# A change to a kernel

A Trainium2 kernel in raw Bass. Each change is traced through the code before it is run; then its result is given, and at the end why.

## The inputs

From the reference program:

~~~python
kernel_name = 'mk_xattn_ffn_d4_seqx_r8_612d60'
~~~

The reference program's inputs, by name, type and shape:

~~~text
x: float32 [8, 128, 128]
ctx_1024: float32 [8, 128, 128]
L0_xattn_wq_w: float32 [128, 128]
L0_xattn_wq_b: float32 [128]
L0_xattn_wk_w: float32 [128, 128]
L0_xattn_wk_b: float32 [128]
L0_xattn_wv_w: float32 [128, 128]
L0_xattn_wv_b: float32 [128]
L0_xattn_wo_w: float32 [128, 128]
L0_xattn_wo_b: float32 [128]
L0_ffn_Wg: float32 [128, 8]
L0_ffn_gamma: float32 [8, 128]
L0_ffn_beta: float32 [8, 128]
L0_ffn_W1: float32 [8, 128, 512]
L0_ffn_b1: float32 [8, 512]
L0_ffn_W2: float32 [8, 512, 128]
L0_ffn_b2: float32 [8, 128]
L1_xattn_Wk: float32 [128, 128]
L1_xattn_bk: float32 [128]
L1_xattn_Wv: float32 [128, 128]
L1_xattn_bv: float32 [128]
L1_xattn_Wq: float32 [16, 128, 128]
L1_xattn_bq: float32 [16, 128]
L1_xattn_Wo: float32 [2048, 128]
L1_xattn_bo: float32 [128]
L1_xattn_Wg: float32 [128, 512]
L1_xattn_bg: float32 [512]
L1_xattn_Wl: float32 [128, 512]
L1_xattn_bl: float32 [512]
L1_xattn_Wm: float32 [512, 128]
L1_xattn_bm: float32 [128]
L1_xattn_g1: float32 [128]
L1_xattn_b1: float32 [128]
L1_xattn_g2: float32 [128]
L1_xattn_b2: float32 [128]
L1_ffn_Wg: float32 [128, 16]
L1_ffn_bg: float32 [16]
L1_ffn_bias: float32 [16]
L1_ffn_W1: float32 [16, 128, 256]
L1_ffn_b1: float32 [16, 256]
L1_ffn_W2: float32 [16, 256, 128]
L1_ffn_b2: float32 [16, 128]
L2_xattn_Wq: float32 [128, 128]
L2_xattn_bq: float32 [128]
L2_xattn_Wk: float32 [128, 128]
L2_xattn_bk: float32 [128]
L2_xattn_Wv: float32 [128, 128]
L2_xattn_bv: float32 [128]
L2_xattn_Wo: float32 [128, 128]
L2_xattn_bo: float32 [128]
L2_ffn_router_w: float32 [8, 128]
L2_ffn_w_gate: float32 [8, 128, 512]
L2_ffn_w_up: float32 [8, 128, 512]
L2_ffn_w_down: float32 [8, 512, 128]
L3_xattn_w_sim: float32 [384]
L3_xattn_b_sim: float32 [1]
L3_xattn_W_qv: float32 [512, 128]
L3_xattn_b_qv: float32 [128]
L3_ffn_router_w: float32 [8, 128]
L3_ffn_router_b: float32 [8]
L3_ffn_w1: float32 [8, 128, 512]
L3_ffn_b1: float32 [8, 512]
L3_ffn_w2: float32 [8, 512, 128]
L3_ffn_b2: float32 [8, 128]
L3_ffn_gamma: float32 [128]
L3_ffn_beta: float32 [128]
~~~

## The kernel

This version passes the check below. Parts that the changes do not touch are left out, as marked.

~~~python
import concourse.bass as bass
from concourse import mybir
from contextlib import ExitStack
NB, P, D = 8, 128, 128
T = NB * P
H = 16
DH = D // H
E0, F0 = 8, 512
E1, F1 = 16, 256
E2, F2 = 8, 512
F3 = 512
FM = 512
# ... lines 13 to 17 left out
    at = 0
# ... lines 19 to 22 left out
_place(COLS, [("bq0", 1), ("bk0", 1), ("gamma0", E0), ("beta0", E0 + 1), ("b1_0", E0 * F0 // P),
              ("bk1", 1), ("bq1", H), ("bg1", FM // P), ("bl1", FM // P), ("b1_1", E1 * F1 // P),
              ("bq2", 1), ("bk2", 1), ("w1s", 1), ("w2s", 1), ("w3s", 1), ("b1_3", F3 // P)])
_place(ROWS, [("bv0", D), ("bo0", D), ("bv1", D), ("bo1", D), ("bm1", D), ("g1", D), ("be1", D),
# ... lines 27 to 37 left out
def pipelined(eng, order, groups, iterations, close):
    for stage, n, back in stages(order, groups, True, False):
        stage(0, n)
    close()
    if iterations > 1:
        with eng.Fori(1, iterations) as it:
            for stage, n, back in stages(order, groups, True, True):
                stage(it - back, n)
            close()
    for stage, n, back in stages(order, groups, False, True):
        stage(iterations - 1, n)
    close()
class Steps:
    def __init__(self, eng, sem):
        self.eng, self.sem, self.n = eng, sem, 0
# ... lines 53 to 55 left out
    def close(self):
# ... lines 57 to 60 left out
def build(nc, x_in, ctx_in, ctxT_in, cols_in, rows_in, sq_in, w0_in, w1q_in, w1o_in, w1m_in, w1_in,
# ... lines 62 to 69 left out
    with ctx:
        def sb(name, shape, dt=F32):
            return ctx.enter_context(nc.sbuf_tensor(name, shape, dt))
        def sem(name):
            return ctx.enter_context(nc.semaphore(name))
# ... lines 75 to 80 left out
        iv = sb("values_ctx", [P, NB, D])
        mv = sb("values_state", [P, NB, D])
        xm = iv
# ... lines 84 to 91 left out
        scratch = sb("scratch", [P, 10, 512])
        hT_all = sb("hidden", [P, 2, 4, 512])
        def part(at, **sizes):
            return scratch[:, at:at + 2, :].rearrange("p a (h t) -> p a h t", **sizes)
# ... lines 96 to 105 left out
        qmk = part(2, t=P)
        mva = part(4, t=D)
        heads = part(6, t=D)
        y_wide = scratch[:, 8, :]
        hT = hT_all
        normed = scratch[:, 4:8, :].rearrange("p (s a) t -> p s (a t)", s=2)
# ... lines 112 to 117 left out
        cw_wide = scratch[:, 0:4, :].rearrange("p (s a) t -> p s (a t)", s=2)
# ... lines 119 to 133 left out
        def head_part(pair, h):
            return pair[h // 8][:, h % 8 * D:(h % 8 + 1) * D]
        def head_group(raw, k):
            return raw[:, 8 * k:8 * k + 8, :].rearrange("p h d -> p (h d)")
# ... lines 138 to 144 stand in the diff
        mean_var = sb("mean_var", [P, NB, 2])
        var_eps = sb("var_eps", [P, NB])
        rstd = sb("rstd", [P, NB])
        neg_max = sb("neg_max", [P, 8, 4])
        neg_max8 = neg_max[:, :, :].rearrange("p (n a) i -> p n (a i)", a=2)
        UNITS = 2 * NB
# ... lines 151 to 156 stand in the diff
        self_arg = sb("self_arg", [P, 2, 4])
        self_exp = sb("self_exp", [P, 2, 4])
        self_w = sb("self_weight", [P, 2, 4])
        ranked = sb("ranked", [P, P + 8])
# ... lines 161 to 180 left out
        def col(name, i=0, n=1):
            at = COLS[name][0] + i
            return cols[:, bass.ds(at, n)] if not isinstance(at, int) else cols[:, at:at + n]
# ... lines 184 to 198 left out
        bank = [banks[i // 2][:, i % 2, :] for i in range(8)]
# ... lines 200 to 217 left out
        dve_steps = sem("dve_steps")
# ... lines 219 to 248 left out
        keptT_done = sem("keptT_done")
        v_kept_ready = sem("v_kept_ready")
        y_attn_done = sem("y_attn_done")
# ... lines 252 to 257 stand in the diff
        wide_probsT_ready = sem("wide_probsT_ready")
        qmk_ready = sem("qmk_ready")
        self_w_ready = sem("self_w_ready")
        mva_ready = sem("mva_ready")
# ... lines 262 to 264 left out
        headsT_ready = sem("headsT_ready")
# ... lines 266 to 342 left out
        class FFN:
            def __init__(self, experts, width, gated, first, bias, up_bias):
                self.E, self.FC, self.gated = experts, width // P, gated
                self.first, self.bias, self.up_bias = first, bias, up_bias
# ... lines 347 to 367 left out
        class Experts(FFN):
            def __init__(self, experts, width, gated, first, bias, before, cw_rows):
                super().__init__(experts, width, gated, first, bias, None)
# ... lines 371 to 429 left out
        def halves(eng, order, f, close, between={}, before_last=None, after_first=None):
# ... lines 431 to 535 left out
        def _(pool):
            st = Steps(pool, pool_steps)
            pool.memset(ident[:, :], 0.0).then_inc(st.sem, st.one())
            pool.memset(head_mask[:, :], 1.0).then_inc(st.sem, st.one())
            pool.memset(neg_half[:, :], -0.5).then_inc(st.sem, st.one())
            pool.memset(ones[:, :], 1.0).then_inc(st.sem, st.one())
# ... lines 542 to 689 left out
            def mlp_rows():
                pool.wait_ge(rows_wanted, 1)
                pool.sem_inc(rows_wanted, -1)
                pool.tensor_tensor(mv[:, :, :], xm[:, :, :], row_b("bm1"), ALU.add).then_inc(rows_added, 1)
                pool.tensor_tensor(x[:, :, :], x[:, :, :], row_b("be2"), ALU.add).then_inc(rows_added, 1)
# ... lines 695 to 703 left out
            def wide_attention():
                def self_products(it, n):
                    if n % 16 == 0:
                        pool.wait_ge(keys_ready, 3 + n // 16)
                    pool.wait_ge(qh_ready, n + 1)
                    tok = slice(n // 16 * 512, n // 16 * 512 + 512)
                    pool.tensor_tensor(scratch[:, 2 + n % 2, :], scratch[:, n % 2, :], qT[:, tok], ALU.mult)\
# ... lines 711 to 719 left out
                def add_row(it, n):
                    four = slice(0, 4) if n == 9 else slice(4, 8)
                    pool.tensor_tensor(xn[:, four, :], xn[:, four, :],
                                       row("bo1")[:, None, :].broadcast_to([P, 4, D]), ALU.add)\
# ... lines 724 to 742 left out
                pipelined(pool, [(lambda it, n: inverse_roots((0,)), (15,), 12), (self_values, range(32), 4),
# ... lines 744 to 748 left out
                          32, 1, st.close)
# ... lines 750 to 761 left out
            pool.memset(scratch[:, 8:10, :], 0.0).then_inc(st.sem, st.one())
# ... lines 763 to 777 left out
        def _(act):
            st = Steps(act, act_steps)
            def evacuate_transposed(dst, also=(), split=False, at=0):
                for half in range(2):
# ... lines 782 to 784 left out
                    act.activation(dst[:, tokens], bank[at + half][:, :], ACT.Copy).then_inc(st.sem, st.one())
                    if split:
                        act.activation(in_hi[:, 0, tokens], bank[at + half][:, :], ACT.Copy)\
# ... lines 788 to 794 left out
                st.close()
            def enter_halves(f, begun=False):
                def take(half):
# ... lines 798 to 801 left out
                    act.activation(in_hi[:, 0, tokens], source, ACT.Copy).then_inc(st.sem, st.one())
                    act.activation(xnT[:, tokens], source, ACT.Copy).then_inc(st.sem, st.one())
# ... lines 804 to 809 left out
            def enter_narrow(prune):
                for half in range(2):
                    tokens = slice(half * 512, (half + 1) * 512)
                    act.wait_ge(keys_projected, 2 * prune + half + 1)
                    act.activation(in_hi[:, 0, tokens], bank[2 + half][:, :], ACT.Identity,
                                   bias=col("bk2" if prune else "bk0")).then_inc(keys_rounded, 1)
                for half in range(2):
# ... lines 817 to 819 left out
                    act.activation(xnT[:, tokens], bank[half][:, :], ACT.Copy).then_inc(feat_ready, 1)
            def narrow_attention(prune):
                def exps(it, n):
                    act.wait_ge(neg_max_ready[prune], n + 1)
                    for i in range(8):
                        h = 8 * (n % 2) + i
                        act.activation(prob[:, n // 2 % 2, h, :], b8(n % (2 if prune else 3))[:, i, :], ACT.Exp,
                                       bias=neg_max8[:, n % 4, i:i + 1],
                                       accum_out=z[:, n // 2 % 2, h:h + 1]).then_inc(exps_done[prune], 1)
                def copy_first(it, n):
                    act.wait_ge(first_turned[prune], n + 1)
                    h = 8 * (n % 2)
                    act.activation(probT_all[n // 4 % 2][:, n // 2 % 2, h:h + 4, :], b4(6), ACT.Copy)\
                        .then_inc(first_copied[prune], 1)
                if prune:
                    pipelined(act, [(exps, range(UNITS), 1), (copy_first, range(UNITS), 2)], UNITS, 1, st.close)
                else:
                    pipelined(act, [(exps, range(UNITS), 1)], UNITS, 1, st.close)
            def round_heads():
                act.wait_ge(w1_attn_loaded, 32)
                for raw, hi in ((wq1, wq_hi), (wo1, wo_hi)):
                    for k in range(2):
                        act.activation(hi[k], head_group(raw, k), ACT.Copy).then_inc(attn_rounded, 1)
            def evacuate_context_keys():
                for half in range(2):
                    act.wait_ge(projected_act, half + 1)
                    act.activation(kT[:, half * 512:(half + 1) * 512], bank[2 + half][:, :], ACT.Identity,
                                   bias=col("bk1")).then_inc(keys_ready, 1)
            def evacuate_state_keys(it, half):
                act.wait_ge(projected_act, half + 3)
                act.activation(qT[:, half * 512:(half + 1) * 512], bank[2 + half][:, :], ACT.Identity,
                               bias=col("bk1")).then_inc(keys_ready, 1)
            def take_tokens(it, half):
# ... lines 853 to 855 left out
                act.activation(xnT[:, tokens], bank[4 + half][:, :], ACT.Copy).then_inc(feat_ready, 1)
                act.activation(in_hi[:, 0, tokens], bank[4 + half][:, :], ACT.Copy)\
                    .then_inc(input_hi_ready, 1)
            def wide_attention():
                def copy_probsT(it, n):
                    act.wait_ge(wide_probsT_done, n + 1)
                    act.activation(probT[:, 0, 4 * (n % 2):4 * (n % 2) + 4, :], b4(3), ACT.Copy)\
                        .then_inc(wide_probsT_ready, 1)
# ... lines 864 to 869 stand in the diff
                def exps(it, n):
                    act.wait_ge(wide_max_ready, n + 1)
                    for i in range(4):
                        act.activation(prob[:, 0, 4 * (n % 2) + i, :], b4(1 + n % 2)[:, i, :],
                                       ACT.Exp, bias=neg_max[:, n % 8, i:i + 1], scale=SC1,
                                       accum_out=z[:, 0, 4 * (n % 2) + i:4 * (n % 2) + i + 1])\
                            .then_inc(wide_probs_ready, 1)
                    act.activation(self_exp[:, n % 2, :], self_arg[:, n % 2, :], ACT.Exp)\
# ... lines 878 to 886 stand in the diff
                act.activation(gap_exp[:, :], gap[:, :], ACT.Exp).then_inc(gap_exp_ready, 1)
            def ffn(f, enter=True, begun=False):
                tokens_in = enter_halves(f, begun) if enter else None
                def hidden(i, n):
                    half, e = n % 2, 2 * i + n // 2
                    for fc in range(f.FC):
# ... lines 893 to 896 left out
                        kw = {"bias": col(f.bias, e * f.FC + fc)} if f.bias else {}
# ... lines 898 to 902 left out
                halves(act, order, f, st.close, {2: router_exp} if f.E > 1 else {})
            def mixed(f):
                tokens_in = enter_halves(f)
                def first_layer(s, fc):
# ... lines 907 to 910 left out
                    kw = {"bias": col(f.bias, e * f.FC + fc)} if f.bias else {}
                    act.activation(h_full[:, j, :], bank[f.hidden_bank(s, fc)][:, :], f.first, **kw)\
                        .then_inc(first_ready, 1)
                def high_part(s, fc):
                    j = f.slot(s, fc)
                    act.wait_ge(weighted_ready, f.weighted_count(s, fc))
                    if f.gated:
                        act.activation(h_hi[:, j, :], bank[f.up_bank(s, fc)][:, :], ACT.Copy).then_inc(hi_ready, 1)
# ... lines 919 to 925 left out
                def round_first(e):
# ... lines 927 to 930 left out
                    act.activation(w_hi[:, e % 2, n], w_in[:, n], ACT.Copy).then_inc(w1_rounded, 1)
                def round_second(e):
# ... lines 933 to 937 left out
                    act.activation(w2_hi[:, e % 2, n], w_out[:, e % 2, n], ACT.Copy).then_inc(w2_rounded, 1)
                def copy_weights():
                    for half in range(2):
                        act.wait_ge(cw_turned, f.at["turned"] + half + 1)
                        act.activation(cwT[0:f.E, half * 512:(half + 1) * 512],
                                       bank[f.turned[half]][0:f.E, :], ACT.Copy).then_inc(cw_rows_ready, 1)
# ... lines 944 to 976 left out
                for half in range(2):
                    act.wait_ge(outputs_done, f.outputs_count(f.steps - 2 + half))
                    act.activation(y_feat[:, 4 * half:4 * half + 4, :], b4(f.sums[half]), ACT.Copy)\
# ... lines 980 to 983 left out
            for dst, half, at, done in ((xnT, 0, 4, feat_ready), (kT, 0, 6, feat_ready_dve),
# ... lines 985 to 987 left out
                act.activation(dst[:, half * 512:(half + 1) * 512], bank[at][:, :], ACT.Copy).then_inc(done, 1)
# ... lines 989 to 991 left out
            take_tokens(0, 0)
            evacuate_state_keys(0, 0)
# ... lines 994 to 1001 left out
            for g in range(2):
                act.wait_ge(x3_neg, 1)
                act.sem_inc(x3_neg, -1)
                for i in range(4):
                    b = 4 * g + i
                    act.activation(prob[:, 0, b, :], b4(g)[:, i, :], ACT.Exp,
                                   bias=neg_max[:, g, i:i + 1], accum_out=z[:, 0, b:b + 1])\
# ... lines 1009 to 1013 left out
            act.activation(batt2[:, :], batt[:, :], ACT.Exp, bias=bstat[:, 0:1],
# ... lines 1015 to 1019 left out
        def _(pe):
            def mm(o, l, rh, start=True, stop=True, **kw):
                return pe.matmul(o, l, rh, start=start, stop=stop, **kw)
            def transpose_half(half, src, at):
                pe.wait_ge(norm_tok_ready, 1)
                pe.sem_inc(norm_tok_ready, -1)
                for i in range(4):
                    t = pe.transpose(b4(at)[:, i, :], src[:, 4 * half + i, :], ident[:, :])
# ... lines 1028 to 1031 left out
            def project(weight, src, at, halves=(0, 1), done=projected):
                for half in halves:
                    mm(bank[at + half][:, :], weight, src[:, half * 512:(half + 1) * 512])\
                        .then_inc(done, 1)
            def project_tok(weight, src, at, halves=(0, 1)):
                for b in range(4 * halves[0], 4 * halves[-1] + 4):
                    m = mm(b4(at + b // 4)[:, b % 4, :], src[:, b * P:(b + 1) * P], weight)
                    if b % 4 == 3:
                        m.then_inc(projected, 1)
            def split_products(o, left, right, start, stop):
                mm(o, left(LOW), right(HIGH), start=start, stop=False)
                mm(o, left(HIGH), right(LOW), start=False, stop=False)
                return mm(o, left(HIGH), right(HIGH), start=False, stop=stop)
            def attention_output(prune, weight, half, at):
                pe.wait_ge(out_copied[prune], (2 if prune else 4) * (half + 1))
                for i in range(4):
                    b = 4 * half + i
                    m = mm(b4(at)[:, i, :], attT[:, b * P:(b + 1) * P], weight)
                m.then_inc(y_attn_done, 1)
            def narrow_attention(prune):
# ... lines 1052 to 1054 left out
                def scores(it, n):
# ... lines 1056 to 1065 left out
                    for left, right in ((q_b_lo, k_mask_hi), (q_b_hi, k_mask_lo), (q_b_hi, k_mask_hi)):
                        for g in range(2):
                            p = slice(32 * (2 * (n % 2) + g), 32 * (2 * (n % 2) + g) + 32)
                            m = mm(banks[n % slots][:, g, :], left[p, at, :],
# ... lines 1070 to 1072 left out
                def turn(it, n):
# ... lines 1074 to 1078 left out
                    for part, done in ((0, first_turned), (1, second_turned)):
# ... lines 1080 to 1083 left out
                        for i in range(4):
                            t = pe.transpose(b4(6 + part)[:, i, :],
                                             prob[:, n // 2 % 2, 8 * (n % 2) + 4 * part + i, :], ident[:, :])
                        t.then_inc(done[prune], 1)
                def head_outputs(o, source, turned, at):
                    for i in range(4):
                        for j in range(4):
                            h = 4 * j + i
                            m = mm(o[32 * j:32 * j + 32, :], source[:, at, h, :], turned[:, at, h, :],
                                   start=(i == 0), stop=(i == 3))
                    return m
                def values(it, n):
# ... lines 1096 to 1099 left out
                    pe.transpose(bank[7][:, 256:256 + P],
                                 r_wide[:, n // 2 % 4, :, :].rearrange("p h d -> p (h d)"), ident[:, :])
                    head_outputs(bank[7][:, 0:P], v_wide, probT_all[0], at).then_inc(out_done[prune], 1)
                def column_sums(it, n):
# ... lines 1104 to 1108 left out
                    for i in range(8):
                        own = slice(32 * (i % 4), 32 * (i % 4) + 32)
                        m = mm(bank[4 + n // 4 % 2][own, 0:P], inverse_column(n, i),
# ... lines 1112 to 1114 left out
                def turn_kept(it, n):
                    pe.wait_ge(kept_ready, n // 4 + 1)
                    pe.transpose(bank[4 + n // 4 % 2][:, P:2 * P], kept[:, :], ident[:, :])\
                        .then_inc(keptT_done, 1)
                def values_kept(it, n):
# ... lines 1120 to 1124 left out
                    for at in range(2):
                        pe.transpose(out_bank[:, at * P:at * P + P],
                                     r_wide[:, n // 4 % 2 * 2 + at, :, :].rearrange("p h d -> p (h d)"), ident[:, :])
# ... lines 1128 to 1139 left out
                if prune:
                    pipelined(pe, [(scores, range(UNITS), 0), (rest_queries, (0,), 0),
                                   (turn_kept, last, 4), (turn, range(UNITS), 2),
# ... lines 1143 to 1145 left out
                else:
                    pipelined(pe, [(scores, range(UNITS), 0), (rest_queries, (0,), 0),
                                   (values, range(1, UNITS, 2), 3), (turn, range(UNITS), 2),
                                   (first_output, (0,), 17)], UNITS, 1, lambda: None)
            def wide_attention():
                def queries(it, n):
                    h, tokens = n % 16, slice(n // 16 * 512, n // 16 * 512 + 512)
                    if n % 16 == 0:
                        pe.wait_ge(input_ready, 1)
                        pe.sem_inc(input_ready, -1)
                    if n == 0:
                        pe.wait_ge(attn_split, 1)
                    elif n == 8:
                        pe.wait_ge(attn_split, 3)
                    split_products(bank[0][:, :], lambda part: head_part((wq_lo, wq_hi)[part], h),
                                   lambda part: (in_lo, in_hi)[part][:, 0, tokens], True, True)\
                        .then_inc(heads_q_done, 1)
                def turn_state(it, n):
                    transpose_half(1, xn, 5)
                def state_rest(it, n):
                    pe.wait_ge(feat_ready, 1)
                    pe.sem_inc(feat_ready, -1)
                    project(w("wk1"), xnT, 2, (1,), projected_act)
# ... lines 1169 to 1182 stand in the diff
                        b = n // 16 * 4 + i
                        mm(b4(1 + n % 2)[:, i, :], qh[:, n % 2, i, :], kT[:, b * P:(b + 1) * P])
                def turn(it, n):
                    pe.wait_ge(wide_probs_ready, 5 * (n + 1))
                    if n == 20:
                        pe.wait_ge(y_read, 1)
                    for i in range(4):
                        t = pe.transpose(b4(3)[:, i, :], prob[:, 0, 4 * (n % 2) + i, :], ident[:, :])
                    t.then_inc(wide_probsT_done, 1)
                def values(it, n):
                    if n == 0:
                        pe.wait_ge(state_values_ready, 2)
                    pe.wait_ge(wide_probsT_ready, n + 1)
                    for i in range(4):
                        m = mm(b4(4)[:, i, :], probT[:, 0, 4 * (n % 2) + i, :], iv[:, n // 16 * 4 + i, :])
# ... lines 1198 to 1203 stand in the diff
                def output(it, n):
                    h = n % 16
                    if n == 0:
                        pe.wait_ge(attn_split, 2)
# ... lines 1208 to 1211 left out
                    pe.wait_ge(headsT_ready, n + 1)
# ... lines 1213 to 1217 left out
                def turn_sums(it, n):
                    pe.wait_ge(y_copied, 1 + n // 16)
                    for i in range(4):
                        t = pe.transpose(b4(3)[:, i, :], y_wide[:, i * P:(i + 1) * P], ident[:, :])
                    t.then_inc(y_turned, 1)
# ... lines 1223 to 1232 stand in the diff
                m.then_inc(router_done, 1)
            def turn_weights(experts):
                pe.wait_ge(cw_ready, 1)
                pe.sem_inc(cw_ready, -1)
# ... lines 1237 to 1240 left out
                for b in range(NB):
                    t = pe.transpose(b4(4 + b // 4)[0:experts, b % 4, :], cw[:, b, 0:experts], ident[:, :])
                t.then_inc(cwT_done, 1)
            def bias_products(b2, experts):
# ... lines 1245 to 1249 left out
                for b in range(NB):
                    m = mm(b4(4 + b // 4)[:, b % 4, :], cwT[0:experts, b * P:(b + 1) * P], b2[0:experts, :])
                m.then_inc(bias_done, 1)
            def ffn(f, b2=None, source=None, router=None):
# ... lines 1254 to 1284 left out
                def output(i, n):
# ... lines 1286 to 1293 left out
                    for t in range(4):
                        tokens = slice(t * P, (t + 1) * P)
                        for fc in range(f.FC):
                            m = mm(b4(f.output_bank(n))[:, t, :], hT[:, half, fc, tokens], f.w2(sub, fc),
# ... lines 1298 to 1308 left out
                if f.gated:
                    hidden(0, 0)
                    transpose_half(1, source, f.entry_bank(1))
                    output(0, 0)
                    hidden(0, 1)
                    routing()
                    output(0, 1)
                    return
                if f.E == 1:
# ... lines 1318 to 1320 left out
                    output(0, 0)
                    hidden(0, 1)
                    routing()
                    output(0, 1)
                    return
                halves(pe, [(hidden, range(4), 0), (output, range(4), 1)], f, lambda: None, {0: routing},
# ... lines 1327 to 1331 left out
            def mixed(f, b2, source, router):
# ... lines 1333 to 1373 left out
                def turn_weights():
# ... lines 1375 to 1378 left out
                    for half in range(2):
                        if f.gated and half == 1:
                            pe.wait_ge(outputs_read, f.read_count(0))
                        for i in range(4):
                            t = pe.transpose(b4(f.turned[half])[0:f.E, i, :], cw[:, 4 * half + i, 0:f.E],
                                             ident[:, :])
                        t.then_inc(cw_turned, 1)
                def plain_output(s):
# ... lines 1387 to 1400 left out
                    for t in range(4):
                        for fc in range(f.FC):
                            m = mm(b4(f.plain_banks[s])[:, t, :], h_full[:, f.slot(s, fc), t * P:(t + 1) * P],
                                   f.w2(sub, fc), start=(fc == 0), stop=(fc == f.FC - 1))
                    m.then_inc(outputs_done, 1)
                def output(s):
# ... lines 1407 to 1513 left out
            pe.transpose(bank[3][0:NB, 0:P], m_sim[:, :], ident[:, :]).then_inc(x3_mT, 1)
# ... lines 1515 to 1532 left out
            pe.transpose(bank[3][:, 256:256 + NB], batt[:, :], ident[0:NB, 0:NB]).then_inc(x3_bT, 1)
# ... lines 1534 to 1545 left out
        def _(dve):
            st = Steps(dve, dve_steps)
            def norm_stats(half, src, eps):
# ... lines 1549 to 1557 left out
                dve.tensor_scalar(var_eps[:, four], mean_var[:, four, 1], eps, None, ALU.add)\
# ... lines 1559 to 1561 left out
            def norm_apply(half, src, dst, give=None, gamma=None, shift=None, meanwhile=None):
# ... lines 1563 to 1573 left out
                for b in batches:
                    if gamma:
                        dve.scalar_tensor_tensor(dst[:, b, :], src[:, b, :], rstd[:, b:b + 1], shift(b),
                                                 ALU.mult, ALU.add).then_inc(st.sem, st.one())
# ... lines 1578 to 1591 left out
            def add_row_to_x(name):
                dve.tensor_tensor(x[:, :, :], x[:, :, :], row_b(name), ALU.add).then_inc(st.sem, st.one())
# ... lines 1594 to 1596 left out
            def copy_queries(prune, half):
                dve.wait_ge(projected, 1)
                dve.sem_inc(projected, -1)
                dve.tensor_scalar(qT[:, half * 512:(half + 1) * 512], bank[6 + half][:, :],
                                  col("bq2" if prune else "bq0"), SC0, ALU.add, ALU.mult)\
                    .then_inc(queries_ready, 1)
            def split_keys(prune):
                for half in range(2):
                    tokens = slice(half * 512, (half + 1) * 512)
                    dve.wait_ge(keys_rounded, 2 * prune + half + 1)
                    dve.scalar_tensor_tensor(in_lo[:, 0, tokens], bank[2 + half][:, :],
                                             col("bk2" if prune else "bk0"), in_hi[:, 0, tokens],
                                             ALU.add, ALU.subtract).then_inc(keys_split, 1)
            def copy_values(dst, at, bias, done=None):
                for half in range(2):
                    dve.wait_ge(projected, 1)
                    dve.sem_inc(projected, -1)
                    token, count = (done, 1) if done else (st.sem, st.one())
                    dve.tensor_tensor(dst[:, 4 * half:4 * half + 4, :], b4(at + half),
                                      row(bias)[:, None, :].broadcast_to([P, 4, D]), ALU.add)\
                        .then_inc(token, count)
            def attention_output(half, at):
# ... lines 1619 to 1624 left out
                dve.tensor_tensor(part, part, b4(at), ALU.add).then_inc(st.sem, st.one())
                norm_stats(half, x, 1e-5)
            def narrow_attention(prune):
                def maxima(it, n):
# ... lines 1629 to 1651 left out
                def scale_out(it, n):
                    dve.wait_ge(out_done[prune], n // 2 + 1)
                    at = n // 2 % 2
                    dve.tensor_copy(out_copy[:, at, :], bank[7][:, 0:P]).then_inc(st.sem, st.one())
                    dve.wait_ge(st.sem, st.n)
                    dve.tensor_tensor(attT[:, n // 2 * P:n // 2 * P + P], out_copy[:, at, :],
                                      bank[7][:, 256:256 + P], ALU.mult).then_inc(out_copied[prune], 1)
                def scale_kept(it, n):
                    dve.wait_ge(out_done[prune], n // 4 + 1)
                    out_bank = bank[4 + n // 4 % 2]
                    both = out_copy[:, :, :].rearrange("p b t -> p (b t)")
# ... lines 1663 to 1704 left out
                st.close()
                last = range(3, UNITS, 4)
                if prune:
                    pipelined(dve, [(pad, (0,), 0), (inverse_sums, range(UNITS), 2), (maxima, range(UNITS), 0),
# ... lines 1709 to 1711 left out
                                    (rank_second, last, 3)], UNITS, 1, st.close)
                else:
                    pipelined(dve, [(inverse_sums, range(UNITS), 2), (maxima, range(UNITS), 0),
                                    (rest_queries, (0,), 0), (scale_out, range(1, UNITS, 2), 3),
                                    (copy_both, range(UNITS), 2), (first_output, (0,), 17)], UNITS, 1, st.close)
# ... lines 1717 to 1726 stand in the diff
                        dve.sem_inc(projected, -1)
                        dve.tensor_tensor(mv[:, 4 * half:4 * half + 4, :], b4(4 + half),
                                          row("bv1")[:, None, :].broadcast_to([P, 4, D]), ALU.add)\
                            .then_inc(state_values_ready, 1)
                def second_tokens(it, n):
                    split_input(1)
                def low_headsT(it, n):
                    dve.wait_ge(headsT_hi_ready, n + 1)
                    dve.tensor_tensor(headsT_lo[:, n % 2, :], bank[5][:, :], headsT_hi32[:, n % 2, :],
# ... lines 1736 to 1742 stand in the diff
                    dve.tensor_tensor(m, m, own, ALU.max).then_inc(st.sem, st.one())
                    dve.wait_ge(st.sem, st.n)
                    dve.tensor_scalar(neg_max[:, n % 8, :], m, -SC1, None, ALU.mult).then_inc(st.sem, st.one())
                    dve.wait_ge(st.sem, st.n)
                    dve.scalar_tensor_tensor(self_arg[:, n % 2, :], own, SC1, neg_max[:, n % 8, :],
                                             ALU.mult, ALU.add).then_inc(wide_max_ready, 1)
                def weights(it, n):
# ... lines 1750 to 1752 left out
                    dve.tensor_tensor(total, z[:, 0, four], self_exp[:, n % 2, :], ALU.add)\
# ... lines 1754 to 1759 left out
                def heads_out(it, n):
                    dve.wait_ge(mva_ready, n + 1)
                    dve.wait_ge(pv_done, n + 1)
                    for i in range(4):
                        dve.scalar_tensor_tensor(heads[:, n % 2, i, :], b4(4)[:, i, :],
                                                 r[:, 0, 4 * (n % 4) + i:4 * (n % 4) + i + 1],
                                                 mva[:, n % 2, i, :], ALU.mult, ALU.add)\
                            .then_inc(heads_ready, 1)
                def residual(it, n):
# ... lines 1769 to 1773 left out
                    dve.tensor_tensor(att[:, four, :], xn[:, four, :], b4(3), ALU.add).then_inc(y_read, 1)
# ... lines 1775 to 1780 left out
                def variance(it, n):
# ... lines 1782 to 1785 left out
                    dve.tensor_scalar(var_eps[:, 0:4], mean_var[:, 0:4, 1], 1e-6, None, ALU.add)\
# ... lines 1787 to 1792 left out
                def scale(it, b):
# ... lines 1794 to 1797 left out
                    for i in (b, b + 1):
                        dve.scalar_tensor_tensor(xm[:, i, :], att[:, i, :], rstd[:, i:i + 1], row("be1"),
                                                 ALU.mult, ALU.add).then_inc(st.sem, st.one())
                    if b == 2:
# ... lines 1802 to 1810 stand in the diff
            def route(experts, biases, give=(), at=7):
                dve.wait_ge(router_done, 1)
                dve.sem_inc(router_done, -1)
                lg = logits[:, :, 0:experts]
# ... lines 1815 to 1818 left out
                for bias in biases:
                    dve.wait_ge(st.sem, st.n)
                    dve.tensor_tensor(lg, lg, row(bias)[:, None, :].broadcast_to([P, NB, experts]), ALU.add)\
# ... lines 1822 to 1837 left out
                dve.tensor_scalar(w_a[:, :], gap_exp[:, :], 1.0, None, ALU.add).then_inc(st.sem, st.one())
# ... lines 1839 to 1854 left out
                dve.tensor_tensor(cw[:, :, 0:experts], cw[:, :, 0:experts], cw_b[:, :, 0:experts], ALU.add)\
# ... lines 1856 to 1868 left out
            def add_biases():
                dve.wait_ge(bias_done, 1)
                dve.sem_inc(bias_done, -1)
                for half in range(2):
                    part = x[:, 4 * half:4 * half + 4, :]
                    dve.tensor_tensor(part, part, b4(4 + half), ALU.add).then_inc(st.sem, st.one())
# ... lines 1875 to 1882 left out
            def scaled_input(e, sub, halves=(0, 1)):
                for half in halves:
                    tokens = slice(half * 512, (half + 1) * 512)
                    for part in (in_hi, normed):
                        dve.tensor_scalar(part[:, sub, tokens], kT[:, tokens], col("gamma0", e),
                                          col("beta0", e), ALU.mult, ALU.add).then_inc(st.sem, st.one())
# ... lines 1889 to 1891 left out
            def ffn(f, finish, between={}, before_last=None):
                def gate(half, fc):
# ... lines 1894 to 1896 left out
                    dve.scalar_tensor_tensor(h, up, col(f.up_bias, fc), h, ALU.add, ALU.mult)\
# ... lines 1898 to 1900 left out
                def output(i, n):
# ... lines 1902 to 1908 left out
                order = [(output, range(4), 1)]
                if f is ffn0:
                    order.insert(0, (next_input, (0, 2), 0))
                st.close()
                if f.gated:
# ... lines 1914 to 1917 left out
                    output(0, 0)
                    before_last(gate)
                    output(0, 1)
                    return
                halves(dve, order, f, st.close, between, before_last)
            def combine(e, n, ps):
                for t in range(4):
                    b = 4 * (n % 2) + t
                    dve.scalar_tensor_tensor(x[:, b, :], ps[:, t, :], cw[:, b, bass.ds(e, 1)],
                                             x[:, b, :], ALU.mult, ALU.add).then_inc(st.sem, st.one())
            def mixed(f, biases):
# ... lines 1929 to 1933 left out
                def weigh(s, fc):
# ... lines 1935 to 1940 left out
                    else:
# ... lines 1942 to 1945 left out
                        dve.scalar_tensor_tensor(h if fc == 0 else source, source, col(f.bias, e * f.FC + fc),
                                                 cw_wide[:, e % 2, half * 512:(half + 1) * 512],
                                                 ALU.add, ALU.mult).then_inc(weighted_ready, 1)
# ... lines 1949 to 1962 left out
                st.close()
# ... lines 1964 to 1987 left out
            def add_sums(half):
# ... lines 1989 to 1991 left out
                dve.tensor_tensor(x[:, f_half, :], x[:, f_half, :], b4(half), ALU.add)\
                    .then_inc(st.sem, st.one())
                dve.wait_ge(st.sem, st.n)
            def residual_into(dst):
                def finish(e, n, ps):
                    part = dst[:, 4 * n:4 * n + 4, :]
                    dve.tensor_tensor(part, part, ps, ALU.add).then_inc(st.sem, st.one())
# ... lines 1999 to 2007 left out
            copy_values(iv, 4, "bv0", values_copied)
# ... lines 2009 to 2021 left out
            def weights0():
                route(E0, [], give=[cw_ready])
                dve.tensor_tensor(cw_sum[:, :], w_a[:, :], w_b[:, :], ALU.add).then_inc(st.sem, st.one())
                dve.wait_ge(st.sem, st.n)
                for b in range(NB):
                    dve.scalar_tensor_tensor(x[:, b, :], xn[:, b, :], cw_sum[:, b:b + 1], x[:, b, :],
                                             ALU.mult, ALU.add).then_inc(st.sem, st.one())
# ... lines 2029 to 2033 left out
            dve.wait_ge(input_ready, 2)
            dve.sem_inc(input_ready, -2)
            norm_apply(0, x, xn, norm_tok_ready)
# ... lines 2037 to 2043 stand in the diff
            def first_block_norm(gate):
                norm_stats(0, mv, 1e-6)
                gate(1, 0)
# ... lines 2047 to 2069 left out
            copy_values(iv, 4, "bv2", values_copied)
# ... lines 2071 to 2080 left out
            def add_features(banks):
                dve.wait_ge(st.sem, st.n)
                for half in range(2):
# ... lines 2084 to 2086 left out
                    dve.tensor_tensor(part, part, b4(banks + half), ALU.add).then_inc(st.sem, st.one())
# ... lines 2088 to 2092 left out
            dve.tensor_scalar(qT[:, :], xnT[:, :], col("w3s"), col("w2s"), ALU.mult, ALU.add)\
# ... lines 2094 to 2118 left out
            dve.tensor_tensor(m_sim[:, :], m_sim[:, :], bank[2][:, 0:NB], ALU.add)\
                .then_inc(st.sem, st.one())
            dve.wait_ge(st.sem, st.n)
            dve.tensor_scalar(m_sim[:, :], m_sim[:, :], row("bsim"), None, ALU.add)\
# ... lines 2123 to 2173 left out
            dve.tensor_tensor(mv[:, :, :], xn[:, :, :], row_b("b2_3"), ALU.add).then_inc(st.sem, st.one())
# ... lines 2175 to 2180 left out
def kernel(**inputs):
# ... lines 2182 to 2189 left out
    def weights(a):
# ... lines 2191 to 2205 left out
    sq = np.concatenate([
# ... lines 2207 to 2209 left out
        weights(g["L3_xattn_W_qv"][None])[0]], axis=1)
# ... lines 2211 to 2232 left out
~~~

## The check

Each version is built for the chip and then run in the instruction-level simulator with its race detector on. The run must end, and the outputs must be finite and agree with the reference within bounds. A version can fail by a data race, a semaphore race, a deadlock, NaN or inf, wrong values, a read of memory that it has not written, or a refusal by the build. The simulator fills memory that was never written with NaN and refuses most reads of bytes that still belong to an earlier tile.

## Change 1, to the kernel above

~~~diff
--- before.py
+++ after.py
@@ -138,7 +138,7 @@
         b2_0 = sb("b2_0", [E0, D])
         b2_1 = sb("b2_1", [E1, D])
         ident = sb("identity", [P, P])
-        ones = sb("ones", [P, 1])
+        ones = sb("ones", [P, 32])
         neg_half = sb("neg_half", [P, NB])
         expert_no = sb("expert_number", [P, E1])
         stats = sb("stats", [P, NB, 6])
@@ -151,6 +151,7 @@
         r_wide = sb("inverse_sums_wide", [P, 4, H, DH])
         r_spread = scratch[:, 8:10, :].rearrange("p a t -> p (a t)")
         out_copy = sb("att_unscaled", [D, 2, P])
+        own_copy = out_copy
         row_max = sb("row_max", [P, 2, 4])
         z = sb("exp_sums", [P, 2, H])
         r = sb("inverse_sums", [P, 2, H])
@@ -252,6 +253,9 @@
         heads_q_done = sem("heads_q_done")
         qh_ready = sem("qh_ready")
         wide_scores_done = sem("wide_scores_done")
+        own_sums_done = sem("own_sums_done")
+        context_values_copied = sem("context_values_copied")
+        own_sums_copied = sem("own_sums_copied")
         wide_max_ready = sem("wide_max_ready")
         wide_probs_ready = sem("wide_probs_ready")
         wide_probsT_done = sem("wide_probsT_done")
@@ -864,6 +868,14 @@
                 def round_headsT(it, n):
                     act.wait_ge(headsT_done, n + 1)
                     act.activation(headsT_hi[:, n % 2, :], bank[5][:, :], ACT.Copy).then_inc(headsT_hi_ready, 1)
+                def queries(it, n):
+                    act.wait_ge(heads_q_done, n + 1)
+                    act.activation(scratch[:, n % 2, :], bank[0][:, :], ACT.Identity, bias=col("bq1", n % 16))\
+                        .then_inc(qh_ready, 1)
+                def copy_own(it, n):
+                    act.wait_ge(own_sums_done, n + 1)
+                    act.activation(own_copy[:, n % 2, :], bank[7][:, n % 2 * P:n % 2 * P + P], ACT.Copy)\
+                        .then_inc(own_sums_copied, 1)
                 def copy_sums(it, n):
                     act.wait_ge(wo_done, 1 + n // 16)
                     act.activation(y_wide, bank[6][:, :], ACT.Copy).then_inc(y_copied, 1)
@@ -878,9 +890,10 @@
                         .then_inc(wide_probs_ready, 1)
                 def enter_mlp(it, n):
                     enter_halves(mlp1)
-                pipelined(act, [(take_tokens, (1,), 0), (evacuate_state_keys, (1,), 0), (enter_mlp, (0,), 35),
-                                (round_headsT, range(32), 5), (copy_probsT, range(32), 3),
-                                (exps, range(32), 2), (copy_sums, (15, 31), 6)], 32, 1, st.close)
+                pipelined(act, [(take_tokens, (1,), 0), (enter_mlp, (0,), 35),
+                                (copy_probsT, range(32), 3), (exps, range(32), 2), (copy_own, range(32), 1),
+                                (queries, range(32), 0), (evacuate_state_keys, (1,), 0), (round_headsT, range(32), 4),
+                                (copy_sums, (15, 31), 6)], 32, 1, st.close)
             def router_exp():
                 act.wait_ge(gap_ready, 1)
                 act.sem_inc(gap_ready, -1)
@@ -1169,14 +1182,19 @@
                     project_tok(w("wv1"), xnT, 4, (0,))
                     pe.wait_ge(keys_ready, 4)
                     project_tok(w("wv1"), xnT, 4, (1,))
-                def self_scores(it, n):
-                    if n > 0:
+                def own_sums(it, n):
+                    if n == 0:
+                        pe.wait_ge(context_values_copied, 2)
+                    else:
                         pe.wait_ge(wide_max_ready, n)
                     pe.wait_ge(qmk_ready, n + 1)
                     for i in range(4):
-                        at = 4 * (n % 2) + i
-                        m = mm(bank[7][:, at:at + 1], qmk[:, n % 2, i, :], ones[:, :])
-                    m.then_inc(wide_scores_done, 1)
+                        m = mm(bank[7][32 * i:32 * i + 32, n % 2 * P:n % 2 * P + P], ones[:, :], qmk[:, n % 2, i, :])
+                    m.then_inc(own_sums_done, 1)
+                def turn_own(it, n):
+                    pe.wait_ge(own_sums_copied, n + 1)
+                    pe.transpose(bank[7][:, 256 + n % 2 * P:256 + n % 2 * P + P], own_copy[:, n % 2, :], ident[:, :])\
+                        .then_inc(wide_scores_done, 1)
                 def scores(it, n):
                     pe.wait_ge(qh_ready, n + 1)
                     for i in range(4):
@@ -1198,6 +1216,8 @@
                     m.then_inc(pv_done, 1)
                 def turn_heads(it, n):
                     pe.wait_ge(heads_ready, 4 * (n + 1))
+                    if n > 0:
+                        pe.wait_ge(headsT_ready, n)
                     for i in range(4):
                         t = pe.transpose(b4(5)[:, i, :], heads[:, n % 2, i, :], ident[:, :])
                     t.then_inc(headsT_done, 1)
@@ -1223,10 +1243,11 @@
                 def enter_mlp(it, n):
                     pe.wait_ge(wide_max_ready, 32)
                     transpose_half(0, iv, mlp1.entry_bank(0))
-                pipelined(pe, [(queries, range(32), 0), (turn_state, (0,), 0), (self_scores, range(32), 1),
-                               (output, range(32), 6), (turn_heads, range(32), 4), (values, range(32), 3),
-                               (turn_sums, (15, 31), 7), (turn, range(32), 2), (scores, range(32), 0),
-                               (state_rest, (0,), 1), (enter_mlp, (0,), 34)], 32, 1, lambda: None)
+                pipelined(pe, [(queries, range(32), 0), (turn_state, (0,), 0), (own_sums, range(32), 1),
+                               (output, range(32), 6), (turn_heads, range(32), 4), (turn_own, range(32), 1),
+                               (values, range(32), 3), (turn_sums, (15, 31), 7), (turn, range(32), 2),
+                               (scores, range(32), 0), (state_rest, (0,), 1), (enter_mlp, (0,), 34)],
+                          32, 1, lambda: None)
             def route(weight, experts, src, at=7):
                 for b in range(NB):
                     m = mm(bank[at][:, b * experts:(b + 1) * experts], src[:, b * P:(b + 1) * P], weight)
@@ -1717,10 +1738,6 @@
             def mlp_norm(half, *args):
                 norm_half(half, att, xm, 1e-6, norm_tok_ready, "g1", lambda b: row("be1"), *args)
             def wide_attention():
-                def queries(it, n):
-                    dve.wait_ge(heads_q_done, n + 1)
-                    dve.tensor_scalar(scratch[:, n % 2, :], bank[0][:, :], col("bq1", n % 16), None, ALU.add)\
-                        .then_inc(qh_ready, 1)
                 def state_values(it, n):
                     for half in range(2):
                         dve.wait_ge(projected, 1)
@@ -1736,7 +1753,7 @@
                                       ALU.subtract).then_inc(headsT_ready, 1)
                 def maxima(it, n):
                     dve.wait_ge(wide_scores_done, n + 1)
-                    own = bank[7][:, 4 * (n % 2):4 * (n % 2) + 4]
+                    own = bank[7][:, 256 + n % 2 * P:256 + n % 2 * P + P:32]
                     m = row_max[:, n % 2, :]
                     dve.tensor_reduce(m, b4(1 + n % 2), X_AX, ALU.max).then_inc(st.sem, st.one())
                     dve.wait_ge(st.sem, st.n)
@@ -1802,9 +1819,9 @@
                         dve.wait_ge(st.sem, st.n)
                         dve.sem_inc(norm_tok_ready, 1)
                 st.close()
-                pipelined(dve, [(low_headsT, range(32), 5), (heads_out, range(32), 4), (weights, range(32), 3),
-                                (queries, range(32), 0), (state_values, (0,), 2), (maxima, range(32), 1),
-                                (second_tokens, (0,), 2), (residual, (15, 31), 7),
+                pipelined(dve, [(heads_out, range(32), 4), (weights, range(32), 3), (state_values, (0,), 2),
+                                (maxima, range(32), 1), (low_headsT, range(32), 4), (second_tokens, (0,), 2),
+                                (residual, (15, 31), 7),
                                 (lambda it, n: split_input(0), (0,), 37),
                                 (statistics, (0, 2), 23), (variance, (0,), 26), (centre, (0, 2), 27),
                                 (scale, (0, 2), 30)], 32, 1, st.close)
@@ -2037,7 +2054,7 @@
             norm_stats(1, x, 1e-5)
             split_input(0)
             norm_apply(1, x, xn, norm_tok_ready)
-            copy_values(iv, 6, "bv1")
+            copy_values(iv, 6, "bv1", context_values_copied)
             wide_attention()
             mlp_norm(1)
             dve.sem_inc(rows_wanted, 1)
~~~

### Trace

1. Hunks in order.
- `ones` grows from [P,1] to [P,32], 124 more bytes per partition.
- `own_copy` becomes a second name for `out_copy` [128,2,128].
- Three semaphores are added: `own_sums_done`, `context_values_copied`, `own_sums_copied`.
- ACT gains `queries` (bank 0 to scratch slots 0,1) and `copy_own` (bank 7 to `own_copy`). Its stage list is reordered, with `round_headsT` at lag 4 instead of 5.
- PE: `self_scores` is replaced by `own_sums` (bank 7, columns 0..255) and `turn_own` (bank 7, columns 256..511). `turn_heads` gains a wait on `headsT_ready`.
- DVE loses `queries`. `maxima` reads bank 7 at step 32, and `low_headsT` moves to lag 4 behind `maxima`.
- The bv1 `copy_values` now increments `context_values_copied` instead of the step semaphore.

2. Values. `mm(bank[7][32 * i:32 * i + 32, ...], ones[:, :], qmk[:, n % 2, i, :])` has a 128x32 stationary operand and a 128x128 moving one, so the output is [32,128]. Every row 32i..32i+31 holds the column sums of token block i. The four blocks fill all 128 partitions before `copy_own` reads them. After the transpose, token t has block i's sum in columns 32i..32i+31. `256 + n % 2 * P:256 + n % 2 * P + P:32` picks columns 0, 32, 64, 96, the largest being 480 of 512. That is the same [P,4] as the old `own`.

3. Operand legality. Output starts 0, 32, 64, 96 are column tile positions, and the Trainium skill's PSUM page allows different column tiles into one bank on disjoint partitions. Each matmul is a closed group, so clearing written-bits loses no partial sum. Each DVE instruction in `maxima` that reads `own` has its other tensor input in SBUF (`row_max`, `neg_max`), so only one tensor comes from PSUM. ACT reads PSUM and writes SBUF with a bias column. `ones` is fully set by `pool.memset(ones[:, :], 1.0)`, and `qmk_ready` comes from a later pool instruction. Whether a left-out line uses `ones[:, :]` as a single column cannot be seen; the printed lines show only the memset and the removed matmul.

4. Can two engines meet in bank 7? Trip 0: `own_sums` waits `context_values_copied` 2, which both halves of the bv1 copy out of banks 6 and 7 supply. `copy_own` waits `own_sums_done` 1, `turn_own` waits `own_sums_copied` 1, and `maxima` waits `wide_scores_done` 1. Trip 1: `own_sums(1)` waits `wide_max_ready` 1, incremented by the last DVE instruction that reads `own`. Trip 31 uses 32, 32, 32 and `wide_max_ready` 31 in the same chain. At the end `pe.wait_ge(wide_max_ready, 32)` stands before the MLP transpose. The bank is handed round one engine at a time.

5. `own_copy` slots. `copy_own(2)` overwrites slot 0 after `own_sums_done` 3. PE issues `own_sums(2)` on trip 3, after `turn_own(0)` on trip 1, and matmuls complete in program order, so the read is over. The narrow-attention use of `out_copy` by DVE lies before the `input_ready` that PE queries wait for, and its next use comes after `maxima(31)`, which waits `turn_own(31)`.

6. Does `wide_scores_done` still cover `scores(n)`? `scores(n)` is issued on trip n and `turn_own(n)` on trip n+1, both on PE, so the transpose's increment follows the scores in completion too. Overwriting banks 1 and 2: `scores(n)` stands after `turn(n-2)`, which waits `wide_probs_ready` 5(n-1), hence for `exps(n-2)` and its maxima.

7. ACT `queries` writing scratch. `queries(2)` overwrites slot 0, read by pool's product 0 and `scores(0)`. It waits `heads_q_done` 3. PE issues that product on trip 2, after `own_sums(0)` on trip 1 (which waits `qmk_ready` 1) and after `scores(0)`. Both readers are finished. Bank 0 is rewritten by PE `queries(n)` only after `scores(n-1)` waited `qh_ready` n, now raised by the ACT read itself.

8. What did the removed DVE block order? Formerly `qh_ready` came after the bv1 copy in DVE order. For bank 7 and `iv`, PE now waits `context_values_copied` 2 on trip 1, before `values(0)` on trip 3 reads `iv`. For bank 2, `scores(1)` needs ACT's `queries(1)`, which follows `evacuate_state_keys(0, 0)` on ACT's strict FIFO queue. Bank 6 is first rewritten by `output(0)` on trip 6, also after that wait. Nothing printed loses its ordering.

9. Start-up cycle check.
- Trip 0: PE queries 0, ACT queries 0, `scores(0)`.
- Trip 1: PE runs queries 1, then `own_sums(0)` on pool's product 0, which needs `keys_ready` 3 and `qh_ready` 1; both exist. ACT runs take_tokens 1, `copy_own(0)`, queries 1, then the state-key evacuation. PE needs them in that order: `turn_own(0)`, `scores(1)`, `state_rest`. `state_rest` waits `keys_ready` 4, supplied by the evacuation, which follows queries 1 and so blocks nothing `scores(1)` needs.
- Trip 2: ACT's `exps(0)` waits `wide_max_ready` 1 from DVE trip 1, then `copy_own(1)`.
The start closes.

10. Middle trip 22, the tightest. PE order is queries 22, own_sums 21, output 16, turn_heads 18, turn_own 21, values 19, turn_sums 15, turn 20, scores 22. ACT order is copy_probsT 19, exps 20, copy_own 21, queries 22, round_headsT 18. DVE order is heads_out 18, weights 19, maxima 21, low_headsT 18, residual 15.
- own_sums 21 needs `wide_max_ready` 21, from DVE trip 21.
- turn_heads 18 needs `heads_ready` 76 (heads_out 18, first on DVE) and `headsT_ready` 18 (low_headsT 17, DVE trip 21).
- copy_probsT 19 needs turn 19 of trip 21; exps 20 needs maxima 20 of trip 21.
- turn 20 waits `y_read` 1 from residual 15, behind maxima 21 and low_headsT 18; their producers turn_own 21, turn_heads 18 and round_headsT 18 all precede turn 20.
No cycle appears.

11. Bank 5 and its copies. The new `headsT_ready` n in `turn_heads(n)` means `low_headsT(n-1)` has read bank 5, and it waited on ACT's rounding. `headsT_hi` and `headsT_lo` slot n%2: `output(n-2)` stands before `turn_heads(n)` on PE trip n+4, and both writers wait on `headsT_done` n+1 or later. `heads` slot n%2: `heads_out(n)` on DVE trip n+4 follows `low_headsT(n-1)` of trip n+3, so `turn_heads(n-2)` is finished. The pool's `mva` guards are left out, and their producers keep their trips.

12. Tail. On trip 34 PE runs `turn_heads(30)`, needing `low_headsT(29)` of DVE trip 33, then the MLP transpose, needing `wide_max_ready` 32 from trip 32. ACT enters the MLP on trip 35, before `round_headsT(31)`, and waits only on that PE transpose. `low_headsT(31)` then follows on DVE trip 35. `self_arg` slot n%2 is rewritten by `maxima(n)` after `turn(n-2)` waited all five increments of `exps(n-2)`.

13. Weighing. The riskiest new access is the three-engine use of bank 7, closed by `pe.wait_ge(wide_max_ready, n)` together with `context_values_copied` 2 on the first trip. The other risk, bank 5 after the lag change, is closed by `pe.wait_ge(headsT_ready, n)`. What remains is an unseen user of `ones` or a left-out pool wait. No printed line fails, so the forecast is a pass.

Verdict before the run: it passes the check (chance of passing: 82 in 100).

### Result

The version passed the check.

## Why change 1 passed

A near version failed with a data race:

~~~text
PsumBankConflict: PSUM bank conflict (core 0): PE WRITE(banks3) and the earlier DVE READ(banks3) both use PSUM bank 7, partitions 0-31, and nothing orders them: the earlier instruction is DVE instruction #353 and engine PE is only synchronized with DVE instructions through #351.
Prior Instruction I-8372 : DVE TensorTensor out=[dt.float32@values_ctx_set+512:[[1024, 128], [1, 512]]] in=[dt.float32@banks3_set+512:[[1024, 128], [1, 512]], dt.float32@rows_set+256:[[1953, 128], [0, 4], [1, 128]]] op=AluOpType.add  update:S[dve_steps]++1
[cut]
~~~

From that version to this one:

~~~diff
--- before.py
+++ after.py
@@ -255,4 +255,5 @@
         wide_scores_done = sem("wide_scores_done")
         own_sums_done = sem("own_sums_done")
+        context_values_copied = sem("context_values_copied")
         own_sums_copied = sem("own_sums_copied")
         wide_max_ready = sem("wide_max_ready")
@@ -890,7 +891,7 @@
                 def enter_mlp(it, n):
                     enter_halves(mlp1)
-                pipelined(act, [(take_tokens, (1,), 0), (evacuate_state_keys, (1,), 0), (enter_mlp, (0,), 35),
+                pipelined(act, [(take_tokens, (1,), 0), (enter_mlp, (0,), 35),
                                 (copy_probsT, range(32), 3), (exps, range(32), 2), (copy_own, range(32), 1),
-                                (queries, range(32), 0), (round_headsT, range(32), 4),
+                                (queries, range(32), 0), (evacuate_state_keys, (1,), 0), (round_headsT, range(32), 4),
                                 (copy_sums, (15, 31), 6)], 32, 1, st.close)
             def router_exp():
@@ -1183,4 +1184,8 @@
                     project_tok(w("wv1"), xnT, 4, (1,))
                 def own_sums(it, n):
+                    if n == 0:
+                        pe.wait_ge(context_values_copied, 2)
+                    else:
+                        pe.wait_ge(wide_max_ready, n)
                     pe.wait_ge(qmk_ready, n + 1)
                     for i in range(4):
@@ -1188,6 +1193,4 @@
                     m.then_inc(own_sums_done, 1)
                 def turn_own(it, n):
-                    if n > 1:
-                        pe.wait_ge(wide_max_ready, n - 1)
                     pe.wait_ge(own_sums_copied, n + 1)
                     pe.transpose(bank[7][:, 256 + n % 2 * P:256 + n % 2 * P + P], own_copy[:, n % 2, :], ident[:, :])\
@@ -2052,5 +2055,5 @@
             split_input(0)
             norm_apply(1, x, xn, norm_tok_ready)
-            copy_values(iv, 6, "bv1")
+            copy_values(iv, 6, "bv1", context_values_copied)
             wide_attention()
             mlp_norm(1)
~~~

The weak place was PSUM bank 7 at the start of the wide attention. The removed DVE `queries` ran after the bv1 `copy_values` in DVE order, so its `qh_ready` told PE that bank 7 had been read. With `queries` on ACT, `qh_ready` says nothing about that DVE read.

This version closes that with `copy_values(iv, 6, "bv1", context_values_copied)` and, before the first matmul into bank 7, `pe.wait_ge(context_values_copied, 2)`: one increment per half, banks 6 and 7. Later trips take `pe.wait_ge(wide_max_ready, n)`, raised after DVE's last read of `own`.

The near version had neither the semaphore nor that wait. Its message names a PE write to bank 7 against DVE #353, an add that writes `values_ctx` from `banks3` with a row operand: the second half of the bv1 copy. PE was synchronized with DVE only through #351. The PE instruction is not named; likely it is the first `own_sums` matmul. The rule comes from the message and agrees with the Trainium skill's PSUM page: two engines on one bank and quadrant need an order.

The near version also placed ACT's state-key evacuation before `queries` and waited for `wide_max_ready` in `turn_own`; what those alone would do is not run.

On a chip. No chip run of this version is shown, and a pass in the simulator leaves that open.

The trace in hindsight. The forecast was right. Step 4 decided it, with step 8 naming the order lost when the DVE block went.

In step 12, `turn_heads(30)` waits `headsT_ready` 30, which is `low_headsT(29)` at trip 29+4=33, so that number stands. Its "waits only on that PE transpose" is unsupported, because `enter_halves` has left-out lines.

Step 5's earlier use of `out_copy`, step 11's `mva` guards and step 3's doubt about `ones` rested partly on left-out lines. The pass settles these doubts for the simulator alone.

When a stage moves to another engine, list what its semaphore implied about earlier work on the old engine, such as a PSUM bank read, and check that each new writer of that bank is still ordered after that read, by its own wait, an earlier wait of its engine or a chain of waits.
